# A change to a kernel

A Trainium2 kernel in raw Bass. Each change is traced through the code before it is run; then its result is given, and at the end why.

## The inputs

The reference program's inputs, by name, type and shape:

~~~text
x: float32 [8, 256, 128]
ctx_1024: float32 [8, 1601, 128]
itok_BxSx64_0_2047: int32 [8, 256, 64]
L0_xattn_Wq: float32 [128, 128]
L0_xattn_bq: float32 [128]
L0_xattn_Wkv: float32 [128, 256]
L0_xattn_bkv: float32 [256]
L0_xattn_Wo: float32 [128, 128]
L0_xattn_bo: float32 [128]
L0_ffn_w1: float32 [8, 352, 128]
L0_ffn_w2: float32 [8, 128, 352]
L0_ffn_w3: float32 [8, 352, 128]
L0_ffn_new_w1: float32 [1, 352, 128]
L0_ffn_new_w2: float32 [1, 128, 352]
L0_ffn_new_w3: float32 [1, 352, 128]
L0_ffn_gate_weight: float32 [8, 128]
L0_ffn_new_gate_weight: float32 [1, 128]
L0_ffn_gate_bias: float32 [1]
L1_xattn_W_q: float32 [128, 128]
L1_xattn_W_kv_down: float32 [128, 128]
L1_xattn_W_kv_up: float32 [256, 128]
L1_xattn_W_out: float32 [128, 128]
L1_ffn_gate_w: float32 [8, 128]
L1_ffn_w_gate: float32 [8, 128, 176]
L1_ffn_w_up: float32 [8, 128, 176]
L1_ffn_w_down: float32 [8, 176, 128]
L1_ffn_sw_gate: float32 [128, 176]
L1_ffn_sw_up: float32 [128, 176]
L1_ffn_sw_down: float32 [176, 128]
L1_ffn_shared_gate_w: float32 [1, 128]
~~~

## The kernel

This version passes the check below. Parts that the changes do not touch are left out, as marked.

~~~python
import numpy as np
import concourse.bass as bass
from concourse import mybir
from contextlib import ExitStack
P = 128
NB, NQ, D = 8, 256, 128
NS = NQ // P
NK = 1601
NK1 = 256
# ... lines 10 to 15 stand in the diff
KC1 = NK1 // P
V1 = HD + 1
QPART = (0, 1, 2, 0, 1, 0)
# ... lines 19 to 24 left out
NE = 9
# ... lines 26 to 29 left out
NEG, BIG = -1e30, 3e38
NPS = 6
NHID = 6
NCW = 5
NBANK = 7
QW, QG = 8, 4
QD = 32
TWO_ONES = float(np.array([1.0, 1.0], np.float32).view(np.uint16)[1::2].copy().view(np.float32)[0])
# ... lines 38 to 45 stand in the diff
          Wq1, Wd1, Wu1, Wout1, gw1, wg, wu, wd, swg, swu, swd, sgw, out):
    f32, bf16, i32, u32 = mybir.dt.float32, mybir.dt.bfloat16, mybir.dt.int32, mybir.dt.uint32
# ... lines 48 to 51 left out
    with ExitStack() as es:
        def sb(name, shape, dt=f32):
            return es.enter_context(nc.sbuf_tensor(name, shape, dt))
# ... lines 55 to 62 left out
        gT = [sb("gT0", [P, NE]), sb("gT1", [P, NE])]
        w1T, w3T, w2T = sb("w1T", [P, F0]), sb("w3T", [P, F0]), sb("w2T", [P, NC0, D])
# ... lines 65 to 86 stand in the diff
        kf0 = [big[:, 1280 * n:1280 * n + 512] for n in range(4)]
        kpart0 = [[big[:, 1280 * n + 512 + 256 * t:1280 * n + 768 + 256 * t].bitcast(bf16) for t in range(3)] for n in range(4)]
        kst = sb("kst", [P, NP, NK + 1], bf16)
        k1st = sb("k1st", [P, NP, NK1], bf16)
        vaug = [sb(f"vaug{k}", [P, KC, H, V1]) for k in range(2)]
        v1_all = sb("v1_all", [P, KC1 * H * V1 + QD - V1])
# ... lines 93 to 96 left out
        qst = sb("qst", [P, NS, H, SLOT], bf16)
# ... lines 98 to 101 left out
        probs = sb("probs", [P, NPS, 512])
        hid = sb("hid", [P, NHID, NQ])
        hid_all = hid[:, :, :].rearrange("p n q -> p (n q)")
        iota_i = hid_all[:, 0:P].bitcast(i32)
# ... lines 106 to 116 left out
        cntT = [sb("cntT", [P, KC1, NQ]), sq_nat[:, 0:4, :].rearrange("p a b -> p (a b)").rearrange("p (c q) -> p c q", c=KC1)]
# ... lines 118 to 131 left out
        ob = psum("ob", 512)
        acc = ob[:, NQ:2 * NQ]
        quarter = [um[:, 512 * k:512 * (k + 1)] for k in range(NBANK)]
# ... lines 135 to 141 left out
        f_psum, f_read, m_psum, u_read = (sem(n) for n in ("f_psum", "f_read", "m_psum", "u_read"))
        nm_ready, m_ready, pv_done, oT_ready, at_ready = (sem(n) for n in ("nm_ready", "m_ready", "pv_done", "oT_ready", "at_ready"))
        m1_ready, mulp, at1_ready = (sem(n) for n in ("m1_ready", "mulp", "at1_ready"))
# ... lines 145 to 161 left out
        class Steps:
            def __init__(self, eng, s):
                self.eng, self.s, self.n = eng, s, 0
            def do(self, ins):
                self.n += 1
                ins.then_inc(self.s, 1)
# ... lines 168 to 188 left out
        for c in range(0, NC0, 4):
            own = range(c, min(c + 4, NC0))
            n = rows(c, F0)
            stage("w2T", w2T[0:n, c:own[-1] + 1, :].rearrange("p c d -> p (c d)"), [w2_nat[:, k * P:k * P + n] for k in own], (w2_in, 16 * 2))
        def stage_kind(g):
# ... lines 194 to 205 stand in the diff
            return (0, u) if u < NC0 else (1, u - NC0)
        def chunk_rows(u):
            l, c = layer(u)
            return rows(c, F0) if l == 0 else P
        def owners(u):
            l, c = layer(u)
            first, last = c * P // WIDTH[l], min((c * P + P - 1) // WIDTH[l], NE - 1)
# ... lines 213 to 224 left out
        F_NEED = {"s0": 1, "s1": 1, "ctx": 1, "key": 1, "val": 1, "lat": 1, "kv1": 1, "all0": 1, "all1": 1, "w1": 1, "sta": 1, "key0": 1, "q1x": 1, "c1x": 1}
        M_NEED = {"part": 2, "pair1": 2, "xT4": 1, "pq0": 1, "mq": 1, "aT0": 1, "o0": 1, "xT1": 1, "gate0": 1, "xT2": 1, "pq1": 1,
# ... lines 227 to 232 stand in the diff
        R = Y0 + CL * NC0 + AT["turn"]
        EARLY, FIRST = int(AT["early"]), int(AT["first"])
        SIDE = int(AT["side"])
        def order():
            at = []
            def put(t, kind, b, n=0):
                at.append((t + SHIFT.get((kind, n), 0.0), len(at), kind, b, n))
            def part_at(b, k):
                own, prep = R * b, R * (b - 1)
                if b == 0:
                    return AT["b_part"] + 0.5 * k if k < FIRST else own + AT["pf"] + AT["pfs"] * (k - FIRST)
# ... lines 244 to 250 stand in the diff
                for n in range(4):
                    put(prep + AT["ctx"] + AT["ctxs"] * n, "ctx", b, n)
                    put(prep + AT["key"] + AT["keys"] * n, "key", b, n)
# ... lines 254 to 258 left out
                put(prep + Y0 + AT["lat"], "lat", b)
                for n in range(2):
                    put(prep + AT["all0"] + AT["all0s"] * n, "all0", b, n)
# ... lines 262 to 275 stand in the diff
                    put(own + 2 * AT["dfs"] * n + AT["eq"], "eq", b, n)
                    put(own + 2 * AT["dfs"] * n + AT["cnt"], "cnt", b, n)
                put(own + AT["kk1"], "key", b, 4)
# ... lines 279 to 290 left out
                    weights = own + Y1 + C1 * (tiles[NT_L1 - 1][2][0] - NC0 - AT["cl1n"]) + 0.01 * (n - NT_L1 + 1) if b < NB - 1 else 0.0
                    put(max(own + Y0 + CL * (tiles[n][2][0] - AT["cl0"]), own + XL + AT["ct0"] + 0.01 * (n - NT_L1 + 1), weights), "cl", b, n)
# ... lines 293 to 297 left out
                step = AT["pair"] if b < NB - 1 else AT["pairl"]
                first, back, chunk, each = chain + AT["pair0"], chain, chain + Y1, C1
                if b == NB - 2:
# ... lines 301 to 309 stand in the diff
                    put(chunk + each * v, "gu", b, NC0 + v)
                    put(chunk + each * v + AT["hd"], "hd", b, NC0 + v)
                    put(chunk + each * v + AT["cm"], "cm", b, NC0 + v)
                    put(chunk + each * v + AT["dk1"], "dk", b, NC0 + v)
                for n in range(NT_L1):
                    put(max(chunk + each * (tiles[n][2][0] - NC0 - AT["cl1n"]), back + AT["ct1"] + 0.01 * (n + 1)), "cl", b, n)
# ... lines 316 to 349 left out
        for kind, b in {ev[:2] for ev in EV}:
            own = [ev[2] for ev in EV if ev[:2] == (kind, b) and (kind != "part" or ev[2] % PARTS == PARTS - 1)]
            assert own == sorted(own) or kind in ("sta", "std", "cl")
        turn, users, loads = {}, {}, {}
        for kind in ("gu", "hd", "cm", "dk", "cl", "acc"):
# ... lines 355 to 359 left out
                users["cl", ev[1], tile_of[ev[2]]] = turn[ev] + 1
# ... lines 361 to 379 left out
        fill, slot, rel, place, u_free, serial = {}, {}, {}, {}, {}, {}
# ... lines 381 to 437 left out
        def _(sp):
            def load_ctx0(n):
                c0, c1 = 4 * n, min(4 * n + 4, KC - 1)
# ... lines 441 to 496 left out
            for ev in EV:
# ... lines 498 to 516 left out
                elif kind == "key0":
                    c0, w = MMAX * n, min(MMAX, NK - n * MMAX)
# ... lines 519 to 521 left out
                elif kind == "key":
                    nkey += 1
                    c0, w = (MMAX * n, min(MMAX, NK - n * MMAX)) if n < 4 else (0, NK1)
# ... lines 525 to 533 left out
                elif kind == "rel1":
# ... lines 535 to 539 left out
                    for term in range(NT):
                        src = k1_parts[KPART[term]].rearrange("(a h d) k -> h d a k", h=2, d=HD)
                        for hh in range(2):
                            r = SLOT * hh + HD * term
                            sp.dma_start(k1st[r:r + HD, :, :], src[hh]).then_inc(k1st_in, 16)
                elif kind == "rel":
                    if n == 0:
                        if b == 0:
                            sp.wait_ge(key0_out, 16 * 3 * 4)
                            sp.wait_ge(kst_one, 1)
                            sp.wait_ge(kst_half, 1)
# ... lines 551 to 557 stand in the diff
                            r = SLOT * hh + HD * term
                            sp.dma_start(kst[r:r + HD, 2 * n:2 * n + 2, 0:NK], src[hh, :, 2 * n:2 * n + 2, :]).then_inc(kst_in[n], 16)
                elif kind in ("ct0", "ct1"):
                    l = int(kind[-1])
                    sp.wait_ge(u_read, rel[ev] + 1)
                    if b >= 1:
                        sp.wait_ge(hw_ready, users["cl", b - 1, (len(tiles), NT_L1)[l] - 1])
# ... lines 565 to 579 left out
        def _(pe):
# ... lines 581 to 583 left out
            def context_T(bank, g):
                for c in range(4 * g, min(4 * g + 4, KC)):
                    kn = rows(c, NK)
# ... lines 587 to 600 left out
            def all_queries(bank, q, half):
                for k in range(8):
# ... lines 603 to 615 stand in the diff
                    pe.wait_ge(f_read, f_free[ev])
                if u_free[ev] > 0:
                    pe.wait_ge(u_read, u_free[ev])
                return quarter[place[ev][0]]
            def max_part(b, k):
# ... lines 621 to 624 left out
                if k % (4 * PARTS) == 0:
                    pe.wait_ge(f_read, fill["all0", b, p // 4] + 1)
                free_bank(("part", b, k))
                own = [quarter[q] for q in place["part", b, k]]
                n = min(KM, NK - j * KM)
                for hh in range(2):
                    o = SLOT * hh
# ... lines 632 to 665 stand in the diff
                own = [quarter[q] for q in place["pair1", b, p]]
                if p == 0:
                    pe.wait_ge(k1st_in, 16 * 2 * NT * (b + 1))
                    pe.wait_ge(u_read, rel["mq", b, 0] + 1)
                pe.wait_ge(f_read, fill["all1", b, p // 4] + 1)
                for hh in range(2):
                    pe.matmul(own[hh], identb[:, :], maskq[:, :, :].rearrange("p s k -> p (s k)"), start=True, stop=False)
                for s in range(NS):
                    for hh in range(2):
                        o = SLOT * hh
# ... lines 676 to 703 stand in the diff
                n = chunk_rows(u)
                if c == 0:
                    pe.wait_ge(u_read, rel[("xT1", "xT3")[l], b, 0] + 1)
# ... lines 707 to 714 left out
                pe.matmul(g[0:n, NQ:2 * NQ], wb, xnT[l][:, :], start=True, stop=True).then_inc(gu_ready, 1)
# ... lines 716 to 733 left out
            for ev in EV:
# ... lines 735 to 785 left out
                elif kind == "val":
                    bank = free_bank(ev)
                    pe.wait_ge(f_read, fill["ctx", b, n] + 1)
                    for c in range(4 * n, min(4 * n + 4, KC)):
                        kn = rows(c, NK)
                        m = pe.matmul(bank[0:kn, (c % 4) * P:(c % 4 + 1) * P], ctxT[:, c * P:c * P + kn], wkv_sb[:, D:2 * D], start=True, stop=True)
                    m.then_inc(f_psum, 1)
                elif kind == "lat":
# ... lines 794 to 796 left out
                    pe.matmul(bank[:, 0:NK1], wd1T[:, :], ctxT[:, 0:NK1], start=True, stop=True).then_inc(f_psum, 1)
                elif kind == "kv1":
# ... lines 799 to 801 left out
                    m.then_inc(f_psum, 1)
                elif kind == "all0":
                    bank = free_bank(ev)
                    pe.wait_ge(qst_ready, b + 1)
# ... lines 806 to 816 stand in the diff
                    pe.wait_ge(onehot_ready, NCNT * b + n + 1)
                    for q in range(QW):
                        m = pe.matmul(cnt[:, q, :], onehot[:, n % 2, q, :], idx_c[:, QW * n + q, :], start=True, stop=True)
                    m.then_inc(m_psum, 1)
                elif kind == "xT4":
                    bank = free_bank(ev)
                    pe.wait_ge(ln_ready, norm_no("n4", b))
                    halves_T(bank, lambda s: xn[:, s, :])
                    pe.wait_ge(idxf_ready, b + 1)
                    pe.transpose(bank[:, NQ:NQ + P], idx_f[:, :, :].rearrange("p s k -> p (s k)"), ident[:, :]).then_inc(m_psum, 1)
# ... lines 827 to 851 left out
                elif kind == "gate0":
# ... lines 853 to 856 left out
                    gate(bank, 0).then_inc(m_psum, 1)
                elif kind == "pq1":
# ... lines 859 to 861 left out
                    pe.wait_ge(u_read, rel["xT2", b, 0] + 1)
                    project(bank, xnT[0], wq1T[:, :]).then_inc(m_psum, 1)
                elif kind == "all1":
                    bank = free_bank(ev)
                    pe.wait_ge(qst1_ready, b + 1)
                    all_queries(bank.bitcast(bf16), qst1, n).then_inc(f_psum, 1)
                elif kind == "pair1":
# ... lines 869 to 876 stand in the diff
                    weigh1(b, n)
                elif kind in ("c1", "c1x"):
                    bank = free_bank(ev)
                    pe.wait_ge(f_read, fill["w1", b, n] + 1)
                    combine(bank, oT1).then_inc((m_psum, f_psum)[kind == "c1x"], 1)
                elif kind == "aT1":
                    bank = free_bank(ev)
                    pe.wait_ge(at1_ready, b + 1)
                    halves_T(bank, lambda s: att1[:, s, :, :].rearrange("p h d -> p (h d)")).then_inc(m_psum, 1)
# ... lines 886 to 891 left out
                elif kind == "gate1":
                    bank = free_bank(ev)
                    pe.wait_ge(u_read, rel["xT3", b, 0] + 1)
                    gate(bank, 1).then_inc(m_psum, 1)
        @block.scalar
        def _(act):
            def copy(o, i):
                return act.activation(o, i, ACT.Copy)
            act.wait_ge(pre_dve, 11)
            copy(veps[:, :, :], neg_half[:, :, :]).then_inc(act_warm, 1)
            act.wait_ge(wkv_in, 16 * 2)
            for ev in EV:
                kind, b, n = ev
                if kind in F_NEED:
                    e = fill[ev]
# ... lines 907 to 914 stand in the diff
                    own_banks = um[:, :].rearrange("p (h k) -> p h k", k=512)[0:kn, place[ev][0]:place[ev][-1] + 1, 0:w]
                    k = (2 * own) % NPS
                    act.activation(probs[0:kn, k:k + 2, 0:w], own_banks, ACT.Exp).then_inc(f_read, 1)
                elif kind == "gu":
# ... lines 919 to 922 left out
                    act.activation(hid[0:nr, own % NHID, :], quarter[place[ev][0]][0:nr, 0:NQ], ACT.Silu).then_inc(th_ready, 1)
                elif kind == "rel" and b == 0:
# ... lines 925 to 928 left out
                    for term in range(NT):
                        src = k_parts[0, KPART[term]].rearrange("(a h d) k -> h d a k", h=2, d=HD)
                        r = SLOT + HD * term
# ... lines 932 to 939 stand in the diff
                elif kind == "ctx":
                    w = min(MMAX, NK - n * MMAX)
                    copy(ctxT[:, n * MMAX:n * MMAX + w], bank[:, 0:w]).then_inc(f_read, 1)
                elif kind == "key":
# ... lines 944 to 950 left out
                    else:
                        copy(kf[:, 0:w], bank[:, 0:w]).then_inc(kf_ready, 1)
                    act.wait_ge(kf_ready, c)
# ... lines 954 to 969 stand in the diff
                    copy(dst, bank[0:height, 0:w]).then_inc(f_read, 1)
                elif kind == "key0":
                    w = min(MMAX, NK - n * MMAX)
                    act.activation(kf0[n][:, 0:w], bank[:, 0:w], ACT.Identity, bias=bk_col[:, 0:1]).then_inc(key0_f, 1)
                    act.wait_ge(key0_f, n + 1).then_inc(f_read, 1)
                    copy(kpart0[n][0][:, 0:w], kf0[n][:, 0:w]).then_inc(key0_high, 1)
                elif kind == "val":
                    nc_ = min(4, KC - 4 * n)
                    kn = rows(4 * n, NK)
                    copy(vaug[b % 2][0:kn, 4 * n:4 * n + nc_, :, 0:HD],
                         bank[0:kn, 0:nc_ * P].rearrange("p (c h d) -> p c h d", c=nc_, h=H)).then_inc(f_read, 1)
                elif kind == "lat":
                    copy(cT[:, :], bank[:, 0:NK1]).then_inc(f_read, 1)
                elif kind == "kv1":
                    copy(v1aug[:, :, :, 0:HD], bank[:, 0:NK1].rearrange("p (c h d) -> p c h d", c=KC1, h=H)).then_inc(f_read, 1)
                elif kind == "all0":
                    copy(qa[:, 4 * n:4 * n + 4, :, :].rearrange("p a s q -> p (a s q)"), bank.bitcast(bf16)).then_inc(f_read, 1)
                elif kind == "all1":
# ... lines 988 to 1002 stand in the diff
                    act.activation(le[:, :, :], lz[:, :, :], ACT.Exp).then_inc(le_ready, 1)
        @block.vector
        def _(dve):
# ... lines 1006 to 1024 left out
            def routing(l, b, st):
# ... lines 1026 to 1050 left out
                                          wtop[:, :, :].rearrange("p s t -> p (s t)").unsqueeze(2).to_broadcast([P, 2 * NS, n]), ALU.mult))
                if l == 1:
                    st.do(dve.reciprocal(cw[1][:, :, 8:9], lz[:, :, 8:9]))
# ... lines 1054 to 1060 stand in the diff
                                         in0=bank[:, 0:NQ].rearrange("p (s n) -> p s n", s=NS), scalar=SCALE,
                                         in1=bqs[:, :].unsqueeze(1).to_broadcast([P, NS, D]), op0=ALU.mult, op1=ALU.add).then_inc(u_read, 1)
                dve.wait_ge(u_read, rel["pq0", b, 0] + 1)
                st.wait()
                high_parts(qst, st).then_inc(qres_ready, 1)
            def gate_scores1(bank, st):
# ... lines 1067 to 1069 left out
                dve.tensor_tensor(lz[:, :, 0:8], g[:, :, 0:8], lneg[:, :].unsqueeze(2).to_broadcast([P, NS, 8]), ALU.add).then_inc(u_read, 1)
# ... lines 1071 to 1085 left out
            for ev in EV:
                kind, b, n = ev
                X = xs[b % 3]
                if kind in M_NEED:
                    bank = quarter[place[ev][0]]
                    pair = um[:, :].rearrange("p (h k) -> p h k", k=512)[:, place[ev][0]:place[ev][-1] + 1, :]
# ... lines 1092 to 1099 left out
                elif kind == "part":
# ... lines 1101 to 1108 left out
                    if n % PARTS == PARTS - 1:
                        dve.wait_ge(u_read, rel[ev] + 1)
                        if own >= 2:
                            dve.wait_ge(m_ready, own - 1)
                        dve.tensor_reduce(nm[:, p % 2, :, :].rearrange("p s h -> p (s h)"), mx[:, p % 2, :, :, :].rearrange("p s h j -> p (s h) j"),
                                          AX, ALU.min).then_inc(nm_ready, 1)
                elif kind == "hd":
# ... lines 1116 to 1118 left out
                    dve.tensor_tensor(h, h, g[0:nr, NQ:2 * NQ], ALU.mult).then_inc(u_read, 1)
                elif kind == "acc":
                    dve.wait_ge(dn_done, 1 + turn["dk", b, NC0 - 1 if n == 0 else NCH - 1])
                    dve.tensor_tensor(X[:, :, :], acc.rearrange("p (s d) -> p s d", s=NS), X[:, :, :], ALU.add).then_inc(acc_read, 1)
# ... lines 1123 to 1141 stand in the diff
                elif kind == "std":
                    dst = stages[n][0]
# ... lines 1144 to 1162 left out
                elif kind == "xT4":
                    if b >= 1:
                        dve.wait_ge(idxc_ready, b)
                    dve.tensor_copy(idx_t[:, :], bank[:, NQ:NQ + P]).then_inc(idxt_ready, 1)
                    dve.tensor_copy(xqT[:, :], bank[:, 0:NQ]).then_inc(u_read, 1)
# ... lines 1168 to 1180 stand in the diff
                elif kind in ("o0", "o1"):
                    if kind == "o0":
                        dve.wait_ge(xb_ready, b + 1)
                    dve.tensor_tensor(X[:, :, :], bank[:, 0:NQ].rearrange("p (s d) -> p s d", s=NS), X[:, :, :], ALU.add).then_inc(u_read, 1)
                elif kind in ("xT1", "xT2"):
                    dve.tensor_copy(xnT[0][:, :], bank[:, 0:NQ]).then_inc(u_read, 1)
                elif kind == "xT3":
                    dve.tensor_copy(xnT[1][:, :], bank[:, 0:NQ]).then_inc(u_read, 1)
# ... lines 1189 to 1204 left out
                elif kind == "msk":
                    dve.wait_ge(u_read, rel["cnt", b, NCNT - 1] + 1)
                    dve.tensor_scalar(maskT[:, :, :], cntT[b % 2][:, :, :], 0.0, NEG, ALU.is_equal, ALU.mult).then_inc(mask_ready, 1)
                elif kind == "mq":
                    dve.tensor_copy(maskq[:, :, :].rearrange("p s k -> p (s k)"), bank.bitcast(bf16)[:, 0:NS * NK1]).then_inc(u_read, 1)
                elif kind == "pq1":
# ... lines 1211 to 1213 left out
                    dve.wait_ge(u_read, rel[ev] + 1)
                    st.wait()
                    high_parts(qst1, st).then_inc(qres1_ready, 1)
# ... lines 1217 to 1224 stand in the diff
                                      AX, ALU.max, negate=True).then_inc(u_read, 1)
        @block.gpsimd
        def _(pool):
# ... lines 1228 to 1230 left out
            def next_indices(b, st):
                pool.wait_ge(idxt_ready, b + 1)
                if b >= 1:
                    pool.wait_ge(m_psum, slot["cnt", b - 1, NCNT - 1] + 1)
# ... lines 1235 to 1261 left out
            st.wait()
            pool.affine_select(out=ident[:, :], in_=ident[:, :], compare_op=ALU.not_equal, fill=1.0, base=0,
# ... lines 1264 to 1275 stand in the diff
            pool.wait_ge(pre_dve, 11)
            for ev in EV:
                kind, b, n = ev
                X = xs[b % 3]
                if kind == "part" and n % PARTS == PARTS - 1:
                    p = n // PARTS
                    pool.wait_ge(nm_ready, NP * b + p + 1)
                    max_parts(qst, nm[:, p % 2, :, :], p, m_ready, NP * b + p + 1, st)
                elif kind == "cm":
                    own, nr = turn[ev], chunk_rows(n)
                    cl = "cl", b, tile_of[n]
# ... lines 1287 to 1354 left out
~~~

## The check

Each version is built for the chip and then run in the instruction-level simulator with its race detector on. The run must end, and the outputs must be finite and agree with the reference within bounds. A version can fail by a data race, a semaphore race, a deadlock, NaN or inf, wrong values, a read of memory that it has not written, or a refusal by the build. The simulator fills memory that was never written with NaN and refuses most reads of bytes that still belong to an earlier tile.

## Change 1, to the kernel above

~~~diff
--- before.py
+++ after.py
@@ -10,6 +10,7 @@
 NIDX = 64
 H, HD = 16, 8
 NP = H // 2
+NF = H // 4
 SLOT = 64
 KC = (NK + P - 1) // P
 KLAST = NK - (KC - 1) * P
@@ -38,8 +39,8 @@
 NM = 4
 KM = (NK + NM - 1) // NM
 MMAX = 512
-AT = {'cl': 0.75, 'cl1': 0.712, 'y1': -0.194, 'y0': 0.0, 'turn': 2.741, 'early': 32, 'first': 8, 'side': 1, 'p0': 1.03, 'p0s': 1.139, 'pf': -2.842, 'pfs': 0.697, 'px': -0.045, 'pxs': 1.201, 'psn': 6.134, 'ldx': 6.705, 'ldc': 2, 'ctx': 1.722, 'ctxs': 3, 'key': 20.43, 'keys': 5.896, 'val': 1.841, 'vals': 1.977, 'rel': 46.109, 'rel3': 7.976, 'n4': 35.264, 'n4a': 37.737, 'xT4': 40.416, 'pq0': 45.686, 'idx': 53.412, 'lat': 14.631, 'all0': 50.235, 'all0s': 0.854, 'q00': -0.617, 'q0': -3.597, 'w0': 2.361, 'ev0': 1.123, 'c0': 2.45, 'dfs': 1.5, 'df': 0.6, 'eq': 3.407, 'cnt': 5.833, 'kk1': 47.116, 'kv1': 48.342, 'nm0': 2.517, 'aT0': 3.214, 'o0': 4.015, 'n1': 4.1, 'n1a': 5.081, 'xT1': 6.202, 'gate0': 6.258, 'le0': 7.981, 'rt0': 8.969, 'msk': 5.445, 'mq': 12.77, 'hd': 0.663, 'n2': 0.43, 'n2a': 1.906, 'xT2': 2.481, 'pq1': 3.678, 'all1': 6.973, 'pair0': 8.803, 'pair': 4.232, 'pairl': 1.336, 'pair1': -0.133, 'q1': 1.982, 's1': 3.149, 'mu': 3.717, 'w1': 4.923, 'c1': 6.247, 'nm1': 47.2, 'aT1': 48.3, 'o1': 48.455, 'n3': 49.3, 'n3a': 50.296, 'xT3': 51.126, 'gate1': 52.618, 'le1': 53.007, 'rt1': 53.285, 'ct0': 10.321, 'ct1': 56.388, 'cm': 1.4, 'dk0': 3.2, 'dk1': 4.2, 'cl0': 2.0, 'cl1n': 1.651, 'b_ctx': 3.028, 'b_key': 1.5, 'b_val': -37.284, 'b_n4': -49.5, 'b_n4a': -47.678, 'b_xT4': -47.547, 'b_pq0': -46.6, 'b_all0': -37.556, 'b_ldw': 2.2, 'b_ldw2': 33.683, 'b_idx': -29.495, 'b_lat': -36.0, 'b_w1': 23.127, 'b_w1s': 1.95, 'b_sq': 36.0, 'b_w2': 42.939, 'b_w2s': 1.387, 'b_part': -20.0, 'b_pre': -46.9, 'b_ldc1': -31.95, 'z_rel1': 25.333, 'z_kv1': 29.559, 'z_mq': 30.079, 'z_pair0': -6.339, 'z_pair': 3.0, 'z_back': -24.258, 'z_chunk': 0.422, 'z_each': 0.489}
-SHIFT = {('cnt', 11): -0.621, ('part', 44): 0.293, ('part', 45): 0.198, ('part', 26): -0.337, ('cnt', 14): -0.483, ('df', 28): -0.156, ('df', 7): 0.309, ('df', 8): 0.309, ('w1', 1): -0.211, ('pair1', 7): 0.319, ('part', 3): -0.1, ('part', 57): -0.306, ('key', 3): -0.019, ('cnt', 12): -0.118, ('mu', 2): -0.526, ('dk', 25): -0.13, ('eq', 6): -0.334, ('eq', 14): 0.727, ('c0', 6): 0.325}
+AT = {'cl': 0.75, 'cl1': 0.712, 'y1': -0.194, 'y0': 0.0, 'turn': 2.741, 'early': 32, 'first': 16, 'side': 1, 'p0': 1.03, 'p0s': 1.139, 'pf': -2.842, 'pfs': 0.697, 'px': -0.045, 'pxs': 1.0, 'psn': 6.134, 'ldx': 6.705, 'ldc': 2, 'ctx': 1.722, 'ctxs': 3, 'key': 20.43, 'keys': 5.896, 'val': 1.841, 'vals': 1.977, 'rel': 46.109, 'rel3': 7.976, 'n4': 35.264, 'n4a': 37.737, 'xT4': 40.416, 'pq0': 45.686, 'idx': 53.412, 'lat': 14.631, 'all0': 50.235, 'all0s': 0.854, 'q00': -0.617, 'q0': -3.597, 'w0': 2.361, 'ev0': 1.123, 'c0': 2.45, 'dfs': 1.5, 'df': 0.6, 'eq': 3.407, 'cnt': 5.833, 'kk1': 47.116, 'kv1': 48.342, 'nm0': 2.517, 'aT0': 3.214, 'o0': 4.015, 'n1': 4.1, 'n1a': 5.081, 'xT1': 6.202, 'gate0': 6.258, 'le0': 7.981, 'rt0': 8.969, 'msk': 5.445, 'mq': 12.77, 'hd': 0.663, 'n2': 0.43, 'n2a': 1.906, 'xT2': 2.481, 'pq1': 3.678, 'all1': 6.973, 'pair0': 8.803, 'pair': 4.232, 'pairl': 1.336, 'pair1': -0.133, 'q1': 1.982, 's1': 3.149, 'mu': 3.717, 'w1': 4.923, 'c1': 6.247, 'nm1': 47.2, 'aT1': 48.3, 'o1': 48.455, 'n3': 49.3, 'n3a': 50.296, 'xT3': 51.126, 'gate1': 52.618, 'le1': 53.007, 'rt1': 53.285, 'ct0': 10.321, 'ct1': 56.388, 'cm': 1.4, 'dk0': 3.2, 'dk1': 4.2, 'cl0': 2.0, 'cl1n': 1.651, 'b_ctx': 3.028, 'b_key': 1.5, 'b_val': -37.284, 'b_n4': -49.5, 'b_n4a': -47.678, 'b_xT4': -47.547, 'b_pq0': -46.6, 'b_all0': -37.556, 'b_ldw': 2.2, 'b_ldw2': 33.683, 'b_idx': -29.495, 'b_lat': -36.0, 'b_w1': 23.127, 'b_w1s': 1.95, 'b_sq': 36.0, 'b_w2': 42.939, 'b_w2s': 1.387, 'b_part': -20.0, 'b_pre': -46.9, 'b_ldc1': -31.95, 'z_rel1': 25.333, 'z_kv1': 29.559, 'z_mq': 30.079, 'z_pair0': -6.339, 'z_pair': 3.0, 'z_back': -24.258, 'z_chunk': 0.422, 'z_each': 0.489, 's1c': 0.5}
+SHIFT = {}
 def rows(c, total):
     return min(P, total - c * P)
 def build(nc, x, ctx_in, itok, Wq, bq, Wkv, bkv, Wo, bo, w1, w2, w3, nw1, nw2, nw3, gw, ngw, gb,
@@ -65,22 +66,22 @@
         wg_sb, wu_sb, wd_sb = sb("wg_sb", [P, NC1 * P]), sb("wu_sb", [P, NC1 * P]), sb("wd_sb", [P, NC1, D])
         sq_nat = sb("sq_nat", [P, 5, P])
         ident, identb = sb("ident", [P, P]), sb("identb", [P, P], bf16)
-        iota_f, iotab = sb("iota_f", [P, P]), sb("iotab", [P, P], bf16)
-        comb = sb("comb", [P, 2 * V1])
+        iota_f, iotab = sb("iota_f", [P, 16]), sb("iotab", [P, P], bf16)
+        comb = sb("comb", [P, 4 * V1])
         xs = [sb(f"x{k}", [P, NS, D]) for k in range(3)]
         xn = sb("xn", [P, NS, D])
         xnT = [sb("xnT0", [P, NQ]), sb("xnT1", [P, NQ])]
         stats, mv = sb("stats", [P, NS, 6]), sb("mv", [P, NS, 2])
         veps, rstd, neg_half = (sb(n, [P, NS, 1]) for n in ("veps", "rstd", "neg_half"))
         euler = sb("euler", [P, NS, NE])
-        big = sb("big", [P, 7456])
+        big = sb("big", [P, 7712])
         onehot = big[:, 0:1024].bitcast(bf16).rearrange("p (n q r) -> p n q r", q=QW, r=P)
         qst1 = big[:, 1024:2048].bitcast(bf16).rearrange("p (s h r) -> p s h r", s=NS, r=SLOT)
         qa1 = big[:, 2048:3072].bitcast(bf16).rearrange("p (a s q) -> p a s q", a=NP, s=NS)
         probs1 = big[:, 3072:5120].rearrange("p (n q) -> p n q", q=512)
         raw1 = big[:, 5120:5408].rearrange("p (s h v) -> p s h v", s=NS, v=V1)
-        qp = big[:, 5408:5664].bitcast(bf16).rearrange("p (n q) -> p n q", n=2)
-        qp1 = big[:, 5664:5920].bitcast(bf16).rearrange("p (n q) -> p n q", n=2)
+        qp = big[:, 5408:5920].bitcast(bf16).rearrange("p (n a q) -> p n a q", n=2, a=2)
+        qp1 = big[:, 7456:7712].bitcast(bf16).rearrange("p (a q) -> p a q", a=2)
         oT1 = big[:, 5920:6176]
         kf = big[:, 6176:6688]
         kpart = [big[:, 6688 + 256 * t:6944 + 256 * t].bitcast(bf16) for t in range(3)]
@@ -194,12 +195,10 @@
             return ("std", "sta")[g % 2]
         PARTS = NS * NM
         NH0 = NP * PARTS
-        NG = (KC + 1) // 2
-        NGB = NP * NG
+        NG = KC
+        NGB = NF * NG
         O_AT, C_AT = 1, 2
         NCNT = P // QW
-        def chunks(j):
-            return range(2 * j, min(2 * j + 2, KC))
         NCH = NC0 + NC1
         WIDTH = (I0, I1)
         def layer(u):
@@ -227,6 +226,7 @@
                   "aT1": 1, "o1": 1, "xT3": 1, "gate1": 1, "ct0": 1, "ct1": 1, "std": 1, "q0": 1, "c0": 1, "cnt": 1, "q1": 1, "c1": 1}
         SERIAL = ("key", "n4a", "n1a", "n2a", "n3a", "le0", "le1")
         XL = 56.0
+        GU = XL / NGB
         CL, C1 = AT["cl"], AT["cl1"]
         Y1 = XL + AT["y1"]
         Y0 = Y1 + C1 * NC1 + AT["y0"]
@@ -244,7 +244,7 @@
                 if k < EARLY:
                     return prep + Y1 + AT["p0"] + AT["p0s"] * (k - k % SIDE)
                 t = AT["px"] + AT["pxs"] * (k - EARLY)
-                return own + t - t % 1.0 + AT["psn"]
+                return own + GU * (t - t % 1.0) + AT["psn"]
             def order_prep(b, own, prep):
                 put(prep + AT["ldx"] if b >= 2 else AT["b_ldc1"], "ldx", b)
                 put(prep + AT["ldc"] if b >= 2 else AT["b_ldc1"], "ldc", b)
@@ -262,14 +262,14 @@
                 for k in range(NH0):
                     put(part_at(b, k), "part", b, k)
             def order_rest(b, own, chain):
-                for p in range(NP):
-                    put(own + NG * p + (AT["q00"] if p == 0 else AT["q0"]), "q0", b, p)
+                for k in range(NF):
+                    put(own + GU * NG * k + (AT["q00"] if k == 0 else AT["q0"]), "q0", b, k)
                 for g in range(NGB):
-                    put(own + g, "s0", b, g)
-                    put(own + g + AT["w0"], "w0", b, g)
-                for p in range(NP):
-                    put(own + NG * (p + 1) + AT["ev0"], "ev0", b, p)
-                    put(own + NG * (p + 1) + AT["c0"], "c0", b, p)
+                    put(own + GU * g, "s0", b, g)
+                    put(own + GU * g + AT["w0"], "w0", b, g)
+                for k in range(NF):
+                    put(own + GU * NG * (k + 1) + AT["ev0"], "ev0", b, k)
+                    put(own + GU * NG * (k + 1) + AT["c0"], "c0", b, k)
                 for n in range(P // QG):
                     put(own + AT["dfs"] * n + AT["df"], "df", b, n)
                 for n in range(NCNT):
@@ -301,9 +301,15 @@
                     step, first, back = AT["z_pair"], chain + XL + AT["z_pair0"], chain + XL + AT["z_back"]
                     chunk, each = chain + R + AT["z_chunk"], AT["z_each"]
                 for p in range(NP):
-                    for kind in ("pair1", "q1", "s1", "mu", "w1", "c1"):
-                        own_kind = kind + "x" if b == NB - 1 and kind in ("q1", "c1") else kind
-                        put(first + step * p + AT[kind], own_kind, b, p)
+                    put(first + step * p + AT["pair1"], "pair1", b, p)
+                for k in range(NF):
+                    t = first + step * (2 * k + 1)
+                    for c in range(KC1):
+                        put(t + AT["s1"] + AT["s1c"] * step * c, "s1", b, KC1 * k + c)
+                        put(t + AT["mu"] + AT["s1c"] * step * c, "mu", b, KC1 * k + c)
+                    put(t + AT["q1"], "q1x" if b == NB - 1 else "q1", b, k)
+                    put(t + AT["w1"] + AT["s1c"] * step, "w1", b, k)
+                    put(t + AT["c1"] + AT["s1c"] * step, "c1x" if b == NB - 1 else "c1", b, k)
                 for kind in ("nm1", "aT1", "o1", "n3", "n3a", "xT3", "gate1", "le1", "rt1", "ct1"):
                     put(back + AT[kind], kind, b)
                 for v in range(NC1):
@@ -551,7 +557,7 @@
                         else:
                             sp.wait_ge(kw_done, 48 * count["key", b, 3])
                     if b >= 1:
-                        sp.wait_ge(f_psum, fill["s0", b - 1, NG * (2 * n + 2) - 1] + 1)
+                        sp.wait_ge(f_psum, fill["s0", b - 1, NG * (n + 1) - 1] + 1)
                     for term in range(NT):
                         src = k_parts[b % 2, KPART[term]].rearrange("(a h d) k -> h d a k", h=2, d=HD)
                         for hh in range(1 if b == 0 else 2):
@@ -603,13 +609,15 @@
                     p, s = divmod(half * 8 + k, NS)
                     m = pe.transpose(bank[:, k * P:(k + 1) * P], q[:, s, 2 * p:2 * p + 2, :].rearrange("p h r -> p (h r)"), identb[:, :])
                 return m
-            def pair_queries(bank, q, p):
-                for s in range(NS):
-                    m = pe.transpose(bank[:, s * P:(s + 1) * P], q[:, s, 2 * p:2 * p + 2, :].rearrange("p h r -> p (h r)"), identb[:, :])
+            def four_queries(bank, q, k):
+                for a in range(2):
+                    for s in range(NS):
+                        m = pe.transpose(bank[:, a * NQ + s * P:a * NQ + (s + 1) * P],
+                                         q[:, s, 4 * k + 2 * a:4 * k + 2 * a + 2, :].rearrange("p h r -> p (h r)"), identb[:, :])
                 return m
             def combine(bank, o):
                 for s in range(NS):
-                    m = pe.matmul(bank[:, s * 2 * V1:(s + 1) * 2 * V1], o[:, s * P:(s + 1) * P], comb[:, :], start=True, stop=True)
+                    m = pe.matmul(bank[:, s * 4 * V1:(s + 1) * 4 * V1], o[:, s * P:(s + 1) * P], comb[:, :], start=True, stop=True)
                 return m
             def free_bank(ev):
                 if f_free[ev] > 0:
@@ -632,34 +640,34 @@
                     m = pe.matmul(own[hh][:, 0:n], qa[o:o + SLOT, p, s, :], kst[o:o + SLOT, p, j * KM:j * KM + n], start=True, stop=True)
                 m.then_inc(m_psum, 1)
             def scores(b, g):
-                p, j = divmod(g, NG)
-                if j == 0:
-                    pe.wait_ge(u_read, rel["q0", b, p] + 1)
+                k, c = divmod(g, NG)
+                kn = rows(c, NK)
+                if c == 0:
+                    pe.wait_ge(u_read, rel["q0", b, k] + 1)
                 free_bank(("s0", b, g))
-                own = [quarter[k] for k in place["s0", b, g]]
+                own = [quarter[q] for q in place["s0", b, g]]
                 if b == 0:
                     keep_clock(1, own[0])
-                for c in chunks(j):
-                    kn = rows(c, NK)
+                for a in range(2):
                     for hh in range(2):
                         o = SLOT * hh
-                        m = pe.matmul(own[hh][0:kn, (c % 2) * NQ:(c % 2 + 1) * NQ], kst[o:o + SLOT, p, c * P:c * P + kn],
-                                      qp[o:o + SLOT, p % 2, :], start=True, stop=True)
+                        m = pe.matmul(own[hh][0:kn, a * NQ:(a + 1) * NQ], kst[o:o + SLOT, 2 * k + a, c * P:c * P + kn],
+                                      qp[o:o + SLOT, k % 2, a, :], start=True, stop=True)
                 m.then_inc(f_psum, 1)
             def weigh(b, g):
-                p, j = divmod(g, NG)
+                k, c = divmod(g, NG)
+                kn = rows(c, NK)
                 pe.wait_ge(f_read, fill["s0", b, g] + 1)
-                if j == 0 and NP * b + p >= 1:
-                    pe.wait_ge(oT_ready, NP * b + p)
+                if c == 0 and NF * b + k >= 1:
+                    pe.wait_ge(oT_ready, NF * b + k)
                 if g == 0 and acc_before["w0", b, g] >= 1:
                     pe.wait_ge(acc_read, acc_before["w0", b, g])
-                for c in chunks(j):
-                    kn = rows(c, NK)
+                for a in range(2):
                     for hh in range(2):
-                        q = QD * (2 * hh + c % 2)
-                        m = pe.matmul(ob[q:q + V1, 0:NQ], vaug[b % 2][0:kn, c, 2 * p + hh, :],
-                                      probs[0:kn, (2 * (NGB * b + g) + hh) % NPS, (c % 2) * NQ:(c % 2 + 1) * NQ],
-                                      start=(j == 0), stop=(c + 2 >= KC), skip_group_check=True, tile_position=(0, q))
+                        q = QD * (2 * a + hh)
+                        m = pe.matmul(ob[q:q + V1, 0:NQ], vaug[b % 2][0:kn, c, 4 * k + 2 * a + hh, :],
+                                      probs[0:kn, (2 * (NGB * b + g) + hh) % NPS, a * NQ:(a + 1) * NQ],
+                                      start=(c == 0), stop=(c == KC - 1), skip_group_check=True, tile_position=(0, q))
                 m.then_inc(pv_done, 1)
             def max_pair(b, p):
                 free_bank(("pair1", b, p))
@@ -676,28 +684,31 @@
                         m = pe.matmul(own[hh][:, s * NK1:(s + 1) * NK1], qa1[o:o + SLOT, p, s, :], k1st[o:o + SLOT, p, :],
                                       start=False, stop=(s == NS - 1))
                 m.then_inc(m_psum, 1)
-            def scores1(b, p):
-                if b < NB - 1:
-                    pe.wait_ge(u_read, rel["q1", b, p] + 1)
-                else:
-                    pe.wait_ge(f_read, fill["q1x", b, p] + 1)
-                free_bank(("s1", b, p))
-                own = [quarter[k] for k in place["s1", b, p]]
-                for c in range(KC1):
+            def scores1(b, n):
+                k, c = divmod(n, KC1)
+                if c == 0:
+                    if b < NB - 1:
+                        pe.wait_ge(u_read, rel["q1", b, k] + 1)
+                    else:
+                        pe.wait_ge(f_read, fill["q1x", b, k] + 1)
+                free_bank(("s1", b, n))
+                own = [quarter[q] for q in place["s1", b, n]]
+                for a in range(2):
                     for hh in range(2):
                         o = SLOT * hh
-                        m = pe.matmul(own[hh][:, c * NQ:(c + 1) * NQ], k1st[o:o + SLOT, p, c * P:(c + 1) * P], qp1[o:o + SLOT, p % 2, :],
+                        m = pe.matmul(own[hh][:, a * NQ:(a + 1) * NQ], k1st[o:o + SLOT, 2 * k + a, c * P:(c + 1) * P], qp1[o:o + SLOT, a, :],
                                       start=True, stop=True)
                 m.then_inc(f_psum, 1)
-            def weigh1(b, p):
-                bank = free_bank(("w1", b, p))
-                pe.wait_ge(mulp, NP * b + p + 1)
+            def weigh1(b, k):
+                bank = free_bank(("w1", b, k))
                 for c in range(KC1):
-                    for hh in range(2):
-                        q = QD * (2 * hh + c)
-                        v = c * H * V1 + (2 * p + hh) * V1
-                        m = pe.matmul(bank[q:q + QD, 0:NQ], v1_all[:, v:v + QD], probs1[:, (2 * p + hh) % 4, c * NQ:(c + 1) * NQ],
-                                      start=True, stop=True, tile_position=(0, q))
+                    pe.wait_ge(mulp, NP * b + KC1 * k + c + 1)
+                    for a in range(2):
+                        for hh in range(2):
+                            q = QD * (2 * a + hh)
+                            v = c * H * V1 + (4 * k + 2 * a + hh) * V1
+                            m = pe.matmul(bank[q:q + QD, 0:NQ], v1_all[:, v:v + QD], probs1[:, (2 * (KC1 * k + c) + hh) % 4, a * NQ:(a + 1) * NQ],
+                                          start=(c == 0), stop=(c == KC1 - 1), skip_group_check=True, tile_position=(0, q))
                 m.then_inc(f_psum, 1)
             def gate_up(b, u):
                 l, c = layer(u)
@@ -806,11 +817,11 @@
                     all_queries(bank.bitcast(bf16), qst, n).then_inc(f_psum, 1)
                 elif kind == "q0":
                     bank = free_bank(ev)
-                    pe.wait_ge(m_ready, NP * b + n + 1)
-                    pair_queries(bank.bitcast(bf16), qst, n).then_inc(m_psum, 1)
+                    pe.wait_ge(m_ready, NP * b + 2 * n + 2)
+                    four_queries(bank.bitcast(bf16), qst, n).then_inc(m_psum, 1)
                 elif kind == "c0":
                     bank = free_bank(ev)
-                    pe.wait_ge(oT_ready, NP * b + n + 1)
+                    pe.wait_ge(oT_ready, NF * b + n + 1)
                     combine(bank, oT).then_inc(m_psum, 1)
                 elif kind == "cnt":
                     cnt = free_bank(ev)[:, 0:QW * NS * KC1].rearrange("p (q n) -> p q n", n=NS * KC1)
@@ -869,8 +880,8 @@
                     max_pair(b, n)
                 elif kind in ("q1", "q1x"):
                     bank = free_bank(ev)
-                    pe.wait_ge(m1_ready, NP * b + n + 1)
-                    pair_queries(bank.bitcast(bf16), qst1, n).then_inc((m_psum, f_psum)[kind == "q1x"], 1)
+                    pe.wait_ge(m1_ready, NP * b + 2 * n + 2)
+                    four_queries(bank.bitcast(bf16), qst1, n).then_inc((m_psum, f_psum)[kind == "q1x"], 1)
                 elif kind == "s1":
                     scores1(b, n)
                 elif kind == "w1":
@@ -907,8 +918,7 @@
                     bank = quarter[place[ev][0]]
                     act.wait_ge(f_psum, e + 1)
                 if kind == "s0":
-                    p, j = divmod(n, NG)
-                    kn, w = rows(2 * j, NK), NQ * len(chunks(j))
+                    kn, w = rows(n % NG, NK), 2 * NQ
                     own = NGB * b + n
                     if own >= 3:
                         act.wait_ge(pv_done, own - 2)
@@ -932,8 +942,8 @@
                         act.dma_start(kst[r:r + HD, 2 * n:2 * n + 2, 0:NK], src[1, :, 2 * n:2 * n + 2, :]).then_inc(kst_in[n], 16)
                 elif kind == "ev0":
                     act.wait_ge(pv_done, NGB * b + NG * (n + 1))
-                    if NP * b + n >= 1:
-                        act.wait_ge(m_psum, slot["c0", b - (n == 0), (n - 1) % NP] + 1)
+                    if NF * b + n >= 1:
+                        act.wait_ge(m_psum, slot["c0", b - (n == 0), (n - 1) % NF] + 1)
                     if n == 0 and b >= 1:
                         act.wait_ge(cw_out, 16 * count["ct0", b - 1, 0])
                     copy(oT[:, :], ob[:, 0:NQ]).then_inc(oT_ready, 1)
@@ -954,16 +964,13 @@
                     copy(kpart[0][:, 0:w], kf[:, 0:w]).then_inc(kp0_ready, 1)
                     act.wait_ge(kp0_ready, c).then_inc(f_read, 1)
                 elif kind == "q1x":
-                    if n >= 2:
-                        act.wait_ge(f_psum, fill["s1", b, n - 2] + 1)
-                    else:
-                        act.wait_ge(f_psum, fill["s1", b - 1, NP - 2 + n] + 1)
-                    copy(qp1[:, n % 2, :], bank.bitcast(bf16)[:, 0:NQ]).then_inc(f_read, 1)
+                    act.wait_ge(f_psum, fill["s1", b - (n == 0), (KC1 * n - 1) % NP] + 1)
+                    copy(qp1[:, :, :].rearrange("p a q -> p (a q)"), bank.bitcast(bf16)[:, 0:2 * NQ]).then_inc(f_read, 1)
                 elif kind == "c1x":
                     if n == 0:
                         act.wait_ge(at1_ready, b)
-                    copy(raw1[:, :, 2 * n:2 * n + 2, :].rearrange("p s h d -> p s (h d)"),
-                         bank[:, 0:NS * 2 * V1].rearrange("p (s n) -> p s n", s=NS)).then_inc(f_read, 1)
+                    copy(raw1[:, :, 4 * n:4 * n + 4, :].rearrange("p s h d -> p s (h d)"),
+                         bank[:, 0:NS * 4 * V1].rearrange("p (s n) -> p s n", s=NS)).then_inc(f_read, 1)
                 elif kind == "sta":
                     dst = stages[n][0]
                     height, w = dst.shape
@@ -988,15 +995,15 @@
                     copy(qa1[:, 4 * n:4 * n + 4, :, :].rearrange("p a s q -> p (a s q)"), bank.bitcast(bf16)).then_inc(f_read, 1)
                 elif kind == "s1":
                     if n >= 2:
-                        act.wait_ge(f_psum, fill["w1", b, n - 2] + 1)
+                        act.wait_ge(f_psum, fill["w1", b, n // KC1 - 1] + 1)
                     k = (2 * n) % 4
                     own_banks = um[:, :].rearrange("p (h k) -> p h k", k=512)[:, place[ev][0]:place[ev][-1] + 1, :]
                     act.activation(probs1[:, k:k + 2, :], own_banks, ACT.Exp).then_inc(f_read, 1)
                 elif kind == "w1":
                     if b == NB - 1 and n >= 1:
                         act.wait_ge(f_psum, fill["c1x", b, n - 1] + 1)
-                    elif NP * b + n >= 1:
-                        act.wait_ge(m_psum, slot["c1", b - (n == 0), (n - 1) % NP] + 1)
+                    elif NF * b + n >= 1:
+                        act.wait_ge(m_psum, slot["c1", b - (n == 0), (n - 1) % NF] + 1)
                     copy(oT1, bank[:, 0:NQ]).then_inc(f_read, 1)
                 elif kind == "le1":
                     act.wait_ge(lz_ready, count[ev])
@@ -1054,7 +1061,7 @@
                 st.link(dve.tensor_tensor(cw[l][:, :, 0:n], pick[:, :, 0, 0:n], pick[:, :, 1, 0:n], ALU.add))
             def queries0(bank, b, st):
                 if b >= 1:
-                    dve.wait_ge(m_psum, slot["q0", b - 1, NP - 1] + 1)
+                    dve.wait_ge(m_psum, slot["q0", b - 1, NF - 1] + 1)
                     dve.wait_ge(qst_ready, b)
                 st.do(dve.memset(qst[:, :, :, KROWS:MROWS], 0.0))
                 dve.scalar_tensor_tensor(out=qs[:, :, :, :].rearrange("p s h d -> p s (h d)"),
@@ -1123,19 +1130,19 @@
                 elif kind in ("ct0", "ct1"):
                     dve.tensor_copy(cwT[int(kind[-1])], bank[0:NE, 0:NQ]).then_inc(u_read, 1)
                 elif kind == "q0":
-                    if NP * b + n >= 2:
-                        dve.wait_ge(f_psum, fill["s0", b - (n < 2), NG * ((n - 2) % NP) + NG - 1] + 1)
-                    dve.tensor_copy(qp[:, n % 2, :], bank.bitcast(bf16)[:, 0:NQ]).then_inc(u_read, 1)
+                    if NF * b + n >= 2:
+                        dve.wait_ge(f_psum, fill["s0", b - (n < 2), NG * ((n - 2) % NF) + NG - 1] + 1)
+                    dve.tensor_copy(qp[:, n % 2, :, :].rearrange("p a q -> p (a q)"), bank.bitcast(bf16)[:, 0:2 * NQ]).then_inc(u_read, 1)
                 elif kind == "q1":
-                    if NP * b + n >= 2:
-                        dve.wait_ge(f_psum, fill["s1", b - (n < 2), (n - 2) % NP] + 1)
-                    dve.tensor_copy(qp1[:, n % 2, :], bank.bitcast(bf16)[:, 0:NQ]).then_inc(u_read, 1)
+                    if NF * b + n >= 1:
+                        dve.wait_ge(f_psum, fill["s1", b - (n == 0), (KC1 * n - 1) % NP] + 1)
+                    dve.tensor_copy(qp1[:, :, :].rearrange("p a q -> p (a q)"), bank.bitcast(bf16)[:, 0:2 * NQ]).then_inc(u_read, 1)
                 elif kind in ("c0", "c1"):
                     r = (raw, raw1)[kind == "c1"]
                     if n == 0 and b >= 1:
                         dve.wait_ge((at_ready, at1_ready)[kind == "c1"], b)
-                    dve.tensor_copy(r[:, :, 2 * n:2 * n + 2, :].rearrange("p s h d -> p s (h d)"),
-                                    bank[:, 0:NS * 2 * V1].rearrange("p (s n) -> p s n", s=NS)).then_inc(u_read, 1)
+                    dve.tensor_copy(r[:, :, 4 * n:4 * n + 4, :].rearrange("p s h d -> p s (h d)"),
+                                    bank[:, 0:NS * 4 * V1].rearrange("p (s n) -> p s n", s=NS)).then_inc(u_read, 1)
                 elif kind == "cnt":
                     dve.tensor_copy(cntT[b % 2].rearrange("p c (s q) -> p q s c", s=NS)[:, QW * n:QW * (n + 1), :, :],
                                     bank[:, 0:QW * NS * KC1].rearrange("p (q s c) -> p q s c", s=NS, c=KC1)).then_inc(u_read, 1)
@@ -1168,13 +1175,13 @@
                 elif kind == "pq0":
                     queries0(bank, b, st)
                 elif kind == "nm0":
-                    dve.wait_ge(u_read, rel["c0", b, NP - 1] + 1)
+                    dve.wait_ge(u_read, rel["c0", b, NF - 1] + 1)
                     normalise(raw, att, rec, st).then_inc(at_ready, 1)
                 elif kind == "nm1":
                     if b < NB - 1:
-                        dve.wait_ge(u_read, rel["c1", b, NP - 1] + 1)
+                        dve.wait_ge(u_read, rel["c1", b, NF - 1] + 1)
                     else:
-                        dve.wait_ge(f_read, fill["c1x", b, NP - 1] + 1)
+                        dve.wait_ge(f_read, fill["c1x", b, NF - 1] + 1)
                     normalise(raw1, att1, rec1, st).then_inc(at1_ready, 1)
                 elif kind in ("aT0", "aT1"):
                     dve.tensor_copy(attT[:, :], bank[:, 0:NQ]).then_inc(u_read, 1)
@@ -1217,8 +1224,8 @@
                 elif kind == "mu":
                     k = (2 * n) % 4
                     dve.wait_ge(f_read, fill["s1", b, n] + 1)
-                    dve.scalar_tensor_tensor(out=probs1[:, k:k + 2, :], in0=probs1[:, k:k + 2, :], scalar=BIG,
-                                             in1=cntT[b % 2].rearrange("p c q -> p (c q)").unsqueeze(1).to_broadcast([P, 2, 512]),
+                    own = probs1[:, k:k + 2, :].rearrange("p h (a q) -> p (h a) q", q=NQ)
+                    dve.scalar_tensor_tensor(out=own, in0=own, scalar=BIG, in1=cntT[b % 2][:, n % KC1, :].unsqueeze(1).to_broadcast([P, 4, NQ]),
                                              op0=ALU.min, op1=ALU.mult).then_inc(mulp, 1)
                 elif kind == "pair1":
                     dve.tensor_reduce(mx1[:, n, :, :], pair.rearrange("p h (s k) -> p h s k", k=NK1),
@@ -1264,12 +1271,12 @@
                                pattern=[[-1, P]], channel_multiplier=1).then_inc(const_ready, 1)
             pool.affine_select(out=identb[:, :], in_=identb[:, :], compare_op=ALU.not_equal, fill=1.0, base=0,
                                pattern=[[-1, P]], channel_multiplier=1).then_inc(const_ready, 1)
-            st.do(pool.tensor_copy(iota_f[:, :], iota_i[:, :]))
+            st.do(pool.tensor_copy(iota_f[:, :], iota_i[:, 0:16]))
             st.do(pool.tensor_copy(iotab[:, :], iota_i[:, :]))
             st.do(pool.memset(idx_c[:, :, :], 0.0))
             st.link(pool.memset(comb[:, :], 0.0))
             for t in range(4):
-                part = comb[QD * t:QD * (t + 1), V1 * (t // 2):V1 * (t // 2 + 1)]
+                part = comb[QD * t:QD * (t + 1), V1 * t:V1 * (t + 1)]
                 st.link(pool.affine_select(out=part, in_=part, compare_op=ALU.not_equal, fill=1.0, base=0,
                                            pattern=[[-1, V1]], channel_multiplier=1))
             pool.memset(kst[:, 0:2, :].rearrange("p a k -> p (a k)").bitcast(f32), TWO_ONES).then_inc(kst_one, 1)
~~~

### Trace

1. The hunks, in order.
 - `NF = H // 4` = 4.
 - `AT`: `first` 8→16, `pxs` 1.201→1.0, new `s1c` 0.5. `SHIFT` is emptied.
 - `iota_f` shrinks to 16 columns and `comb` grows to 4*V1 = 36. `big` grows to 7712. `qp` becomes [2, a=2, q], and `qp1` moves to 7456:7712 with one buffer.
 - `NG` = KC = 13, `NGB` = 52, `chunks` is removed, `GU = XL / NGB` = 56/52.
 - `part_at` multiplies the floored `t` by `GU`.
 - `order_rest` uses `NF` groups of four heads. The layer-1 order has 4 groups of 2 `s1`.
 - The `rel` wait for `kst` names a new `s0`.
 - PE: `four_queries`, `combine`, `scores`, `weigh`, `scores1`, `weigh1`, and the waits on `m_ready`, `oT_ready`, `m1_ready`.
 - ACT: `s0`, `ev0`, `q1x`, `c1x`, `s1`, `w1`.
 - DVE: `queries0`, `q0`, `q1`, `c0`/`c1`, `nm0`/`nm1`, `mu`.
 - Pool: the `iota_f` copy and the `comb` diagonals.

2. Space and views. `big` adds 1024 bytes per partition, `comb` 72, and `iota_f` gives back 448: net +648. The total cannot be formed from the printed lines. `qp` has 512 fp32 = 1024 bf16 = 2*2*256. `qp1` has 256 fp32 = 512 bf16 = 2*256. The `kf0`/`kpart0` views end at 3840+1280 = 5120, below `qp`. The new `qp1` columns have no other printed name. Readers of `iota_f` are left out. These views agree.

3. Is `comb` matched with `oT`? `weigh` writes head 4k+2a+hh at partition 32*(2a+hh). With t = 2a+hh, `comb[QD * t:..., V1 * t:...]` puts the identity at columns 9t, and the zero fill covers the rest. `combine` writes 36 columns per s, and `raw[:, :, 4 * n:4 * n + 4, :]` takes them in head order, 72 columns in all. For t = 3: partitions 96–127, columns 27–35, head 4k+3. The mapping is right.

4. Does accumulation survive `first_mm`? In `weigh` the four outputs occupy four quadrants, `start=(c == 0)`, stop at c = 12. The Trainium skill's PSUM page makes the zero region bank × written quadrants, so one quadrant's start leaves the other three alone. `acc` shares that bank in columns 256–511, and each group's start clears its bits too. The guard before g = 0, `acc_before`, is kept, and starts fall from 8 groups to 4. Closure between `dk` and later groups rests on event times from left-out lines. `weigh1` starts at c = 0 and adds at c = 1 in each quadrant. Its slice of `v1_all` ends at 144+135+32 = 311 = 288+23. In `scores`, hh = 0 and hh = 1 are different row tiles but use `own[0]` and `own[1]`, separate banks.

5. Ring reuse in layer 0. `probs` has 6 slots, a pair per `s0`; own = 3 waits `pv_done` 1, the reader of slots 0–1. The `qp` copy n = 2 of b = 0 waits for `s0` 12, the last reader of group 0. For b = 1, n = 0: (−2)%4 = 2, so `s0` 38 of b = 0. For `oT`, `ev0` n = 1 waits for `c0` 0's `m_psum`, and `weigh` g = 13 waits `oT_ready` 1. `kst` piece n holds pairs 2n and 2n+1, and its reload waits for `s0` 13(n+1)−1, the last of group n. All counts meet.

6. Layer 1. `s1` n = 2 and 3 wait for `w1` 0, which read slots 0–3. `mulp` reaches NP*b+2k+c+1 after `mu` 2k+c. `qp1` copy n = 1 waits for `s1` 1, and n = 0 of b ≥ 1 for `s1` 7 of b−1. `q1` needs `m1_ready` for pair 2n+1. `pair1` of that pair is put at t−0.133 and `q1` at t+1.982, so the order suits. For a step of 4.232, `c1` lies at t+8.363 and the next `q1` at t+10.446. In `mu`, the merged [P,4,256] view and `cntT[:, n % KC1]` match the new layout, where each `s1` holds one key chunk. Nothing fails here.

7. Does every `q0` come after the parts it needs, in the order that PE, DVE and Pool all follow (`for ev in EV`)? The new wait is `pe.wait_ge(m_ready, NP * b + 2 * n + 2)`: `q0` n needs pairs 2n and 2n+1, hence parts through 16n+15.
 - b = 0: `q0` 0 needs part 15, now under `FIRST` = 16, at −20+7.5. `q0` 1 at 14−3.597 = 10.403 needs part 31 at −2.842+0.697*15 = 7.613. `q0` 3 at 42−3.597 = 38.403 needs part 63 at −2.842+0.697*47 = 29.917. All precede.
 - b ≥ 1: parts below 32 are placed from `prep`, the start of the preceding turn, covering `q0` 0 and 1. `q0` 2 at own+28−3.597 = 24.403 needs part 47: t = −0.045+15 = 14.955, floored to 14, 14*56/52 = 15.077, plus 6.134 = 21.211. It precedes.
 - `q0` 3 at own+38.403 needs part 63: t = −0.045+31 = 30.955, floored to 30, 30*56/52 = 32.308, plus 6.134 = own+38.442.
Part 63 thus sorts 0.039 after `q0` 3.

8. Can anything move that pair? `SHIFT` is now empty, so `put` adds 0. Part 62 is at 29*1.0769+6.134 = 37.365, before `q0`; only part 63 is late. Before the change, part 63 sat at 37+6.134 = 43.134 and `q0` 7 at 49−3.597 = 45.403, in order. Lines 316–349, which finish `EV`, are left out, and no printed line reorders by dependence. The printed assertion checks order only inside one kind, so it does not see this.

9. Following b = 1 on PE: `q0` 3 waits `m_ready` ≥ 8+6+2 = 16. The sixteenth increment is Pool's `max_parts(..., NP * b + p + 1, st)` for p = 7, after `nm_ready` 16. DVE raises that at part n = 63, after a reduction over the part's product, and its `m_psum` increment comes from the `max_part` matmul of part 63. That matmul stands behind `q0` 3 in PE's own stream, blocked by its wait. The Trainium skill describes per-engine instruction streams, with PE pulling only LDWEIGHTS ahead, so the matmul cannot pass. The cycle is closed: PE waits for Pool, Pool for DVE, DVE for PE.

10. Weighing. The buffer, bank and counter rewrites agree with each other. The one fault found is the event order in batch 1, independent of engine timing: `q0` 3 is issued before the part that feeds its wait. The forecast is a hang in the second batch, subject only to a reordering in the left-out end of `order`.

Verdict before the run: it deadlocks (chance of passing: 10 in 100).

### Result

The version deadlocked.

~~~text
DeadlockException: Deadlock detected!
simulate(): machine quiescent with 29 timeline(s) still parked — deadlock:
  core 0 I-14607: parked on SemWait { wait: SyncWait { sync_type: semaphore, id: 114, ant_name: Some("f_psum"), wait_mode: sem_ge_imm, wait_value: Some(153), wait_reg: None }, receive_overhead_ns: 4 }
  core 0 I-17895: parked on SemWait { wait: SyncWait { sync_type: semaphore, id: 116, ant_name: Some("m_psum"), wait_mode: sem_ge_imm, wait_value: Some(208), wait_reg: None }, receive_overhead_ns: 11 }
  core 0 I-22010: parked on SemWait { wait: SyncWait { sync_type: semaphore, id: 118, ant_name: Some("nm_ready"), wait_mode: sem_ge_imm, wait_value: Some(16), wait_reg: None }, receive_overhead_ns: 35 }
  core 0 I-317: parked on SemWait { wait: SyncWait { sync_type: semaphore, id: 114, ant_name: Some("f_psum"), wait_mode: sem_ge_imm, wait_value: Some(155), wait_reg: None }, receive_overhead_ns: 0 }
  core 0 I-3886: parked on SemWait { wait: SyncWait { sync_type: semaphore, id: 119, ant_name: Some("m_ready"), wait_mode: sem_ge_imm, wait_value: Some(16), wait_reg: None }, receive_overhead_ns: 29 }
[cut]
~~~

## Trying a fix

Step 7 found it and step 9 closed the cycle. The parked `m_ready` 16 is 8+6+2, `q0` 3 of batch 1; the parked `nm_ready` 16 is 8+7+1, Pool at part 63. The `m_psum` 208 wait is likely DVE's. Part 63 must sort before `q0` 3.

~~~diff
--- before.py
+++ after.py
@@ -41,5 +41,5 @@
 MMAX = 512
 AT = {'cl': 0.75, 'cl1': 0.712, 'y1': -0.194, 'y0': 0.0, 'turn': 2.741, 'early': 32, 'first': 16, 'side': 1, 'p0': 1.03, 'p0s': 1.139, 'pf': -2.842, 'pfs': 0.697, 'px': -0.045, 'pxs': 1.0, 'psn': 6.134, 'ldx': 6.705, 'ldc': 2, 'ctx': 1.722, 'ctxs': 3, 'key': 20.43, 'keys': 5.896, 'val': 1.841, 'vals': 1.977, 'rel': 46.109, 'rel3': 7.976, 'n4': 35.264, 'n4a': 37.737, 'xT4': 40.416, 'pq0': 45.686, 'idx': 53.412, 'lat': 14.631, 'all0': 50.235, 'all0s': 0.854, 'q00': -0.617, 'q0': -3.597, 'w0': 2.361, 'ev0': 1.123, 'c0': 2.45, 'dfs': 1.5, 'df': 0.6, 'eq': 3.407, 'cnt': 5.833, 'kk1': 47.116, 'kv1': 48.342, 'nm0': 2.517, 'aT0': 3.214, 'o0': 4.015, 'n1': 4.1, 'n1a': 5.081, 'xT1': 6.202, 'gate0': 6.258, 'le0': 7.981, 'rt0': 8.969, 'msk': 5.445, 'mq': 12.77, 'hd': 0.663, 'n2': 0.43, 'n2a': 1.906, 'xT2': 2.481, 'pq1': 3.678, 'all1': 6.973, 'pair0': 8.803, 'pair': 4.232, 'pairl': 1.336, 'pair1': -0.133, 'q1': 1.982, 's1': 3.149, 'mu': 3.717, 'w1': 4.923, 'c1': 6.247, 'nm1': 47.2, 'aT1': 48.3, 'o1': 48.455, 'n3': 49.3, 'n3a': 50.296, 'xT3': 51.126, 'gate1': 52.618, 'le1': 53.007, 'rt1': 53.285, 'ct0': 10.321, 'ct1': 56.388, 'cm': 1.4, 'dk0': 3.2, 'dk1': 4.2, 'cl0': 2.0, 'cl1n': 1.651, 'b_ctx': 3.028, 'b_key': 1.5, 'b_val': -37.284, 'b_n4': -49.5, 'b_n4a': -47.678, 'b_xT4': -47.547, 'b_pq0': -46.6, 'b_all0': -37.556, 'b_ldw': 2.2, 'b_ldw2': 33.683, 'b_idx': -29.495, 'b_lat': -36.0, 'b_w1': 23.127, 'b_w1s': 1.95, 'b_sq': 36.0, 'b_w2': 42.939, 'b_w2s': 1.387, 'b_part': -20.0, 'b_pre': -46.9, 'b_ldc1': -31.95, 'z_rel1': 25.333, 'z_kv1': 29.559, 'z_mq': 30.079, 'z_pair0': -6.339, 'z_pair': 3.0, 'z_back': -24.258, 'z_chunk': 0.422, 'z_each': 0.489, 's1c': 0.5}
-SHIFT = {}
+SHIFT = {('part', 63): -0.2}
 def rows(c, total):
     return min(P, total - c * P)
~~~

For b >= 1 part 63 moves from own+38.442 to own+38.242, ahead of `q0` 3 at 38.403 and behind part 62 at 37.365. In batch 0 it moves to 29.717, still behind part 62 at 29.220. No other printed `q0`, `q1` or `w1` precedes what it needs, and no space changes. The risk is bank placement in left-out lines, or a fault in layer 1 or the last batch that the hang hid. Chance of passing: 80 in 100.

The patched version passed the check.

The run confirms that part 63 ahead of `q0` 3 removes the hang, and that no second fault lay behind it in this check; the patched version was not run on a chip. The patch cures the fault by moving one event and keeps all of the change except the empty `SHIFT`. The order still rests on 0.161 between two computed times, which no printed assertion guards.

## Why change 1 failed

The rule comes from the code: PE, DVE and Pool each walk `for ev in EV`, so an event that feeds a wait, and whose own work needs the engine that waits, must sort before the event that waits. Before the change a gap of 2.269 between part 63 and the last `q0` protected this order. A chip would hang too (not run): the Trainium skill gives each engine its own stream, and TensorE pulls only LDWEIGHTS ahead.

The trace in hindsight. The forecast was right. Steps 7 and 9 decided it and hold. Step 9 does not mention that DVE too meets `q0` 3 before part 63, which leaves the cycle intact. Step 7's claim that parts below 32 cover `q0` 0 and 1 rests on `NC0`, `NC1` and so `R`, whose values are left out; the stop at 16 suggests those waits were met. Step 10's reservation about a reordering in the left-out end of `order` is settled by the deadlock. Step 4's closure on `acc` rested on left-out lines; the patched version keeps that code and passes.

To carry over. When a change regroups events placed by computed times and makes one event wait for a later producer, compute the times of the last producer and its waiter in each kind of batch (first, middle and last), floors and scale factors included, and compare them.
